# A change to a kernel

A Trainium2 kernel in Tile. Each change is traced through the code before it is run; then its result is given, and at the end why.

## The reference

~~~python
import numpy as np
import jax
import jax.numpy as jnp
def _softmax(x, axis=-1):
    return jax.nn.softmax(x, axis=axis)
def _gelu(x):
    return jax.nn.gelu(x, approximate=True)
def _silu(x):
    return jax.nn.silu(x)
def _sigmoid(x):
    return jax.nn.sigmoid(x)
def _layernorm(x, axis=-1, eps=1e-05):
    m = jnp.mean(x, axis=axis, keepdims=True)
    v = jnp.var(x, axis=axis, keepdims=True)
    return (x - m) / jnp.sqrt(v + eps)
def _scatter_add(tgt, idx, src, axis=0):
    return tgt.at[idx].add(src)
def _segment_sum(src, seg, n):
    return jax.ops.segment_sum(src, seg, n)
kernel_name = 'mk_adaln_ffn_d1_seqx_r4_50c2d7'
def setup_inputs(seed: int=0):
    np.random.seed(seed)
    _w = jnp.asarray
    def _rec_inputs():
        import jax
        import jax.numpy as jnp
        _rk = jax.random.key(seed)
        x = -1.394e-06 + 0.9999 * jax.random.normal(jax.random.fold_in(_rk, 1), (16, 256, 512), jnp.float32)
        _lenS = 256 - jax.random.randint(jax.random.fold_in(_rk, 7), (16,), 0, max(1, 256 // 4) + 1, jnp.int32)
        _lenS2 = 256 - jax.random.randint(jax.random.fold_in(_rk, 8), (16,), 0, max(1, 256 // 4) + 1, jnp.int32)
        cond_2048 = -0.00499425 + 1.0058 * jax.random.normal(jax.random.fold_in(_rk, 11), (16, 512), jnp.float32)
        return (x, cond_2048)
    x, cond_2048 = _rec_inputs()
    def _L0_cond_setup():
        import jax, jax.numpy as jnp
        import numpy as np
        B, T, D = (16, 128, 512)
        key = jax.random.key(seed)
        k0, k1, k2, k3 = jax.random.split(key, 4)
        scale = 1.0 / np.sqrt(D)
        return {'initial_state': jax.random.normal(k0, (B, D), jnp.float32), 'inputs': jax.random.normal(k1, (B, T, D), jnp.float32), 'W_ih': jax.random.normal(k2, (D, 3 * D), jnp.float32) * scale, 'W_hh': jax.random.normal(k3, (D, 3 * D), jnp.float32) * scale, 'b_ih': jnp.zeros((3 * D,), jnp.float32), 'b_hh': jnp.zeros((3 * D,), jnp.float32)}
    _L0_cond_all = _L0_cond_setup()
    _L0_cond_in = {k: v for k, v in _L0_cond_all.items() if k in ('W_ih', 'W_hh', 'b_ih', 'b_hh')}
    del _L0_cond_all
    def _L0_ffn_setup():
        import jax, jax.numpy as jnp
        import numpy as np
        NUM_EXPERTS = 16
        C = 1.0
        key = jax.random.key(seed)
        k1, k2, k3 = jax.random.split(key, 3)
        b, s, h = (4, 512, 512)
        return {'x': jax.random.normal(k1, (b, s, h), dtype=jnp.float32), 'router_w': jax.random.normal(k2, (h, NUM_EXPERTS), dtype=jnp.float32) * 0.02, 'router_b': jnp.zeros((NUM_EXPERTS,), dtype=jnp.float32), 'expert_w': jax.random.normal(k3, (h, h), dtype=jnp.float32) * 0.02, 'expert_b': jnp.zeros((h,), dtype=jnp.float32)}
    _L0_ffn_all = _L0_ffn_setup()
    _L0_ffn_in = {k: v for k, v in _L0_ffn_all.items() if k in ('router_w', 'router_b', 'expert_w', 'expert_b')}
    del _L0_ffn_all
    return {'x': x, 'cond_2048': cond_2048, 'L0_cond_W_ih': _L0_cond_in['W_ih'], 'L0_cond_W_hh': _L0_cond_in['W_hh'], 'L0_cond_b_ih': _L0_cond_in['b_ih'], 'L0_cond_b_hh': _L0_cond_in['b_hh'], 'L0_ffn_router_w': _L0_ffn_in['router_w'], 'L0_ffn_router_b': _L0_ffn_in['router_b'], 'L0_ffn_expert_w': _L0_ffn_in['expert_w'], 'L0_ffn_expert_b': _L0_ffn_in['expert_b']}
def reference(x, cond_2048, L0_cond_W_ih, L0_cond_W_hh, L0_cond_b_ih, L0_cond_b_hh, L0_ffn_router_w, L0_ffn_router_b, L0_ffn_expert_w, L0_ffn_expert_b):
    import jax
    import jax.numpy as jnp
    def _L0_cond_ref(initial_state, inputs, W_ih, W_hh, b_ih, b_hh):
        import jax, jax.numpy as jnp
        import numpy as np
        B, T, D = (16, 128, 512)
        def cell(h, x):
            gi = x @ W_ih + b_ih
            gh = h @ W_hh + b_hh
            i_r, i_z, i_n = jnp.split(gi, 3, axis=-1)
            h_r, h_z, h_n = jnp.split(gh, 3, axis=-1)
            r = jax.nn.sigmoid(i_r + h_r)
            z = jax.nn.sigmoid(i_z + h_z)
            n = jnp.tanh(i_n + r * h_n)
            h_new = (1.0 - z) * n + z * h
            return (h_new, h_new)
        xs = jnp.swapaxes(inputs, 0, 1)
        _, hs = jax.lax.scan(cell, initial_state, xs)
        return jnp.swapaxes(hs, 0, 1)
    def _L0_ffn_ref(x, router_w, router_b, expert_w, expert_b):
        import jax, jax.numpy as jnp
        import numpy as np
        NUM_EXPERTS = 16
        C = 1.0
        b, s, h = x.shape
        bs = b * s
        k = min(int(bs * C / NUM_EXPERTS), bs)
        xf = x.reshape(bs, h)
        logits = xf @ router_w + router_b
        S = jax.nn.softmax(logits, axis=-1)
        G, idx = jax.lax.top_k(S.T, k)
        tokens = xf[idx]
        out = jnp.einsum('ekh,hd->ekd', tokens, expert_w) + expert_b
        weighted = G[..., None] * out
        y = jnp.zeros((bs, h), dtype=x.dtype).at[idx.reshape(-1)].add(weighted.reshape(-1, h))
        return y.reshape(b, s, h)
    x = x + _L0_ffn_ref(_L0_cond_ref(cond_2048, x, L0_cond_W_ih, L0_cond_W_hh, L0_cond_b_ih, L0_cond_b_hh), L0_ffn_router_w, L0_ffn_router_b, L0_ffn_expert_w, L0_ffn_expert_b)
    return x
_drawn_inputs = setup_inputs
def setup_inputs(seed=0):
    import zlib
    import numpy as np
    out = dict(_drawn_inputs(seed))
    spreads = {'L0_cond_b_ih': (0.0, 0.8),
     'L0_cond_b_hh': (0.0, 0.8),
     'L0_ffn_router_b': (0.0, 0.8),
     'L0_ffn_expert_b': (0.0, 0.718)}
    factors = {'cond_2048': 8.0, 'L0_cond_W_hh': 4.561, 'L0_ffn_router_w': 3.627}
    for name, (base, spread) in spreads.items():
        noise = np.random.default_rng([zlib.crc32(name.encode()), seed]).standard_normal(out[name].shape)
        drawn = base * np.exp(spread * noise) if base else spread * noise
        out[name] = jnp.asarray(drawn.astype(out[name].dtype))
    for name, factor in factors.items():
        out[name] = (out[name] * factor).astype(out[name].dtype)
    return out
~~~

## The kernel

This version passes the check below. Parts that the changes do not touch are left out, as marked.

~~~python
from contextlib import ExitStack
import concourse.bass as bass
import concourse.tile as tile
from concourse import mybir
from concourse.masks import make_identity
from concourse._compat import with_exitstack
F32 = mybir.dt.float32
BF16 = mybir.dt.bfloat16
F16 = mybir.dt.float16
I32 = mybir.dt.int32
AF = mybir.ActivationFunctionType
ALU = mybir.AluOpType
AX = mybir.AxisListType
@with_exitstack
def kernel_body(
    ctx: ExitStack,
    tc: tile.TileContext,
    x: bass.AP,
    cond: bass.AP,
    w_ih: bass.AP,
    w_hh: bass.AP,
    b_ih: bass.AP,
# ... lines 23 to 28 left out
):
    nc = tc.nc
    B, T, D = x.shape
    E = router_w.shape[1]
    P = 128
    QD = 32
    KC = D // P
    TG = P // B
    NG = T // TG
    TOPK = min(B * T // E, B * T)
    const = ctx.enter_context(tc.tile_pool(name="const", bufs=1))
    xs = const.tile([P, NG, D], F32, name="xs")
    ht = const.tile([P, NG, KC, P], F32, name="ht")
    HD = D // 2
    ewr = const.tile([P, KC, E + D], F32, name="ewr")
    lg = const.tile([P, E, NG], F32, name="lg")
    eb = const.tile([P, D], F32, name="eb")
    tot = const.tile([P, NG], F32, name="tot")
    QG = NG * E // P
    GH = P // E
    ident = const.tile([P, P], F32, name="ident")
    same_f = const.tile([P, P], F32, name="same_f")
    same_h = const.tile([P, P], F16, name="same_h")
    row_of = const.tile([P, GH], F32, name="row_of")
    ones_b = const.tile([P, B], F32, name="ones_b")
    zero = const.tile([P, QD], BF16, name="zero")
    nc.gpsimd.memset(zero, 0.0)
    def make_masks():
        make_identity(nc, ident)
        nc.gpsimd.memset(ones_b, 1.0)
        shift = GH.bit_length() - 1
        at = xs[:, RING - 3, 0:3].bitcast(I32)
        nc.gpsimd.iota(at[:, 0:1], pattern=[[0, 1]], base=0, channel_multiplier=1)
        nc.vector.tensor_single_scalar(at[:, 1:2], at[:, 0:1], shift, ALU.logical_shift_right)
        nc.vector.tensor_single_scalar(at[:, 2:3], at[:, 0:1], GH - 1, ALU.bitwise_and)
        at_f = xs[:, RING - 2, 0:3]
        nc.vector.tensor_copy(at_f, at)
        to_i = xs[:, RING - 2, P : 3 * P].bitcast(I32).rearrange("p (o e h) -> p o e h", o=2, h=GH)
        nc.gpsimd.iota(to_i[:, 0, :, :], pattern=[[1, E], [0, GH]], base=0, channel_multiplier=0)
        nc.gpsimd.iota(to_i[:, 1, :, :], pattern=[[0, E], [1, GH]], base=0, channel_multiplier=0)
        to = xs[:, RING - 3, P : 3 * P].rearrange("p (o n) -> p o n", o=2)
        nc.vector.tensor_copy(to, to_i.rearrange("p o e h -> p o (e h)"))
        nc.vector.tensor_scalar(same_f, to[:, 0, :], at_f[:, 1:2], None, ALU.is_equal)
        nc.vector.tensor_copy(same_h, same_f)
        nc.vector.tensor_scalar(row_of, to[:, 1, 0:GH], at_f[:, 2:3], None, ALU.is_equal)
    def begin_sums(bank):
        n = bank.shape[-1]
        for j in range(KC):
            nc.tensor.matmul(
                bank[QD * j : QD * (j + 1)],
                zero,
                zero[:, 0:E].unsqueeze(1).to_broadcast([P, n // E, E]),
                start=True,
                stop=True,
                tile_position=(0, QD * j),
            )
    early_groups = list(range(16))
    late_groups = [g for g in range(NG) if g not in early_groups]
    AHEAD = 6
    RING = NG - 5
    def wide(g):
        return ht[:, g, :, :].rearrange("p k d -> p (k d)")
    ps_m = ctx.enter_context(tc.tile_pool(name="ps_m", bufs=2, space=bass.MemoryType.PSUM))
    def late_part(g, pe, k, cols):
        for j in range(KC):
            q = slice(QD * j, QD * (j + 1))
            nc.tensor.matmul(
                pe[q, cols],
                ht[:, g, k, q],
                ewr[:, k, E:][:, cols],
                start=False,
                stop=(k == KC - 1),
                tile_position=(0, QD * j),
                skip_group_check=True,
            )
    whole, halves_d = slice(0, D), [slice(0, HD), slice(HD, D)]
    quarters = [slice(P * i, P * (i + 1)) for i in range(KC)]
    late_items = [(g, whole) for g in late_groups[:-1]] + [(late_groups[-1], half) for half in halves_d]
    late = []
# ... lines 108 to 110 left out
    def late_begin(pool):
        g, cols = late_items[len(late_done) + len(late)]
        pe = pool.tile([P, D], F32, name="pe", tag="pe")
        nc.scalar.copy(pe[:, cols], eb[:, cols])
        late.append(pe)
    def late_parts():
        for i, (g, cols) in enumerate(late_items):
            pe = late[0]
            for k in range(KC):
                for part in [cols] if gated or cols != whole else quarters:
                    late_part(g, pe, k, part)
                    if k == KC - 1 and part.stop == cols.stop:
                        if i + 2 < len(late_items):
                            late_begin(ps_m if (i + 2) % 6 < 2 else late_pool[0])
                        late.pop(0)
                        late_done.append((g, cols))
# ... lines 127 to 133 left out
    def expert_for(n):
        for _ in range(n):
            next(parts, None)
    with (
        tc.tile_pool(name="wts", bufs=1) as wts,
        tc.tile_pool(name="xa", bufs=1) as xap,
        tc.tile_pool(name="xT", bufs=2) as xtp,
        tc.tile_pool(name="gates", bufs=1) as gp,
        tc.tile_pool(name="states", bufs=1) as sp,
        tc.tile_pool(name="ps_g", bufs=1, space=bass.MemoryType.PSUM) as ps_g,
    ):
        hs = sp.tile([P, KC, 2 * TG + 1, B], F32, name="hs")
        def slot(s):
            return 1 + (s - 1) % (2 * TG) if s else 0
        wih = wts.tile([P, KC, 3, D], F32, name="wih")
        whh = wts.tile([P, KC, 3, D], F32, name="whh")
        bias = wts.tile([P, 4, P], F32, name="bias")
# ... lines 151 to 153 left out
        rb = wts.tile([P, E], F32, name="rb")
        b_raw = xs[0:2, RING - 8 : RING - 5, :]
        b_n = xs[0:1, RING - 5, :]
        c0 = xs[:, RING - 4, 0:P]
        ones = wts.tile([2, QD], F32, name="ones")
        nc.vector.memset(ones, 1.0)
        r_bank, n_bank, z_bank, x_bank0, x_bank1, l_bank = banks = [
            ps_g.tile([P, D], F32, name=f"gates{i}") for i in range(6)
        ]
        rr, hn, zz = ([bank[:, P * i : P * (i + 1)] for i in range(2)] for bank in (r_bank, n_bank, z_bank))
        lgt = l_bank[:, 0:P]
        def quadrant(j, m=QD):
            return slice(QD * j, QD * j + m)
        def columns(ap, j):
            return ap.rearrange("p (c j i) -> p j c i", j=KC, i=QD)[:, j]
        def load_rows(dst, src, form):
            rows = src.rearrange(form, c=KC)
            for h in range(2):
                ks = slice(KC // 2 * h, KC // 2 * (h + 1))
                queues[h].dma_start(out=dst[:, ks, :], in_=rows[:, ks, :])
        xT = {}
        def load_xa(g, xa, j, qs):
            for o in range(2):
                q = QD * j + B * o
                qs[o].dma_start(
                    out=xa[q : q + B],
                    in_=x[:, g * TG + o : (g + 1) * TG : 2, j * P : (j + 1) * P],
                )
        def load_x(g, j, s):
            cols = slice(j * P, (j + 1) * P)
            nc.gpsimd.tensor_copy(xs[0:1, g, cols][:, 0:1], hs[0:1, 0, slot(s), 0:1])
            nc.sync.dma_start(out=xs[:, g, cols], in_=x[:, g * TG : (g + 1) * TG, cols])
        def new_xa():
            return xap.tile([P, TG // 2, P], F32, name="xa")
        def turn_x(g, xa, pairs=slice(0, TG // 2)):
            if g not in xT:
                xT[g] = xtp.tile([P, TG // 2, P], F32, name="xt")
            nc.vector.transpose(
                xT[g][:, pairs, :].rearrange("p q (c r) -> p q c r", c=KC),
                xa[:, pairs, :].rearrange("p q (i c) -> p q c i", c=KC),
            )
        queues = (nc.sync, nc.scalar)
        ET = mybir.EngineType
        xa0, xa1, xa2 = (xs[:, RING - 11 + i, :].rearrange("p (q d) -> p q d", d=P) for i in range(3))
        with tc.manual_schedule(engines={ET.SP, ET.Activation, ET.Pool}):
            def load_gates(dst, src, gates, form):
                for i, gate in gates:
                    load_rows(dst[:, :, i, :], src[:, gate * D : (gate + 1) * D], form)
            load_gates(wih, w_ih, [(0, 0), (1, 2)], "(p c) n -> p c n")
            for j in range(KC):
                load_xa(0, xa0, j, (queues[j // 2], queues[j // 2]))
            load_gates(wih, w_ih, [(2, 1)], "(p c) n -> p c n")
            load_gates(whh, w_hh, [(0, 0), (2, 2), (1, 1)], "(c p) n -> p c n")
            for dst, src in (
                (b_raw[0:1], b_ih.rearrange("(o g d) -> o g d", o=1, d=D)),
                (b_raw[1:2], b_hh.rearrange("(o g d) -> o g d", o=1, d=D)),
                (b_n, b_hh[2 * D :].rearrange("(o d) -> o d", o=1)),
            ):
                nc.gpsimd.dma_start(out=dst, in_=src)
            for j in range(KC):
                load_xa(1, xa1, j, (nc.gpsimd, nc.gpsimd))
            nc.gpsimd.memset(c0, 0.0)
            for j in range(KC):
                nc.gpsimd.dma_start(
                    out=c0[QD * j : QD * j + B, :].rearrange("b (c i) -> b c i", c=KC), in_=columns(cond, j)
                )
            for j in range(KC):
                load_xa(2, xa2, j, (nc.sync, nc.sync))
            nc.sync.dma_start(out=ewr[:, :, E:], in_=expert_w.rearrange("(c p) n -> p c n", c=KC))
            nc.sync.dma_start(out=ewr[:, :, 0:E], in_=router_w.rearrange("(c p) n -> p c n", c=KC))
            nc.gpsimd.dma_start(out=rb, in_=router_b.rearrange("(o e) -> o e", o=1).to_broadcast([P, E]))
            nc.sync.dma_start(out=eb, in_=expert_b.rearrange("(o d) -> o d", o=1).to_broadcast([P, D]))
        def biases(bank):
            for i, rows in enumerate((b_raw[:, 0, :], b_raw[0:1, 2, :], b_raw[:, 1, :], b_n)):
                for j in range(KC):
                    nc.tensor.matmul(
                        bank[quadrant(j), P * i : P * (i + 1)],
                        ones[0 : rows.shape[0]],
                        columns(rows, j),
                        start=(i == 0),
                        stop=True,
                        tile_position=(0, QD * j),
                        skip_group_check=True,
                    )
        turned = gp.tile([P, P], F32, name="nT")
        def of_step(ap, odd):
            return ap.rearrange("p (c q b) -> p c q b", q=2, b=B)[:, :, odd, :]
        def gather(g):
            n = TG - 1 if g == NG - 1 else TG
            at = slot(g * TG + 1)
            for k in range(KC):
                nc.gpsimd.tensor_copy(
                    ht[:, g, k, :].rearrange("p (b t) -> p b t", t=TG)[:, :, 0:n],
                    hs[:, k, at : at + n, :].rearrange("p t b -> p b t"),
                )
        def logits(pl, ks, groups=range(KC), t=slice(0, TG)):
            by_t = lambda ap: ap.rearrange("p (b t) -> p b t", t=TG)[:, :, t]
            for k in ks:
                for g in groups:
                    q = quadrant(g % KC, E)
                    n = slice(0, P) if t == slice(0, TG) else None
                    nc.tensor.matmul(
                        pl[q, n] if n else by_t(pl[q]),
                        ewr[:, k, 0:E],
                        ht[:, g, k, n] if n else by_t(ht[:, g, k, :]),
                        start=False,
                        stop=(k == KC - 1),
                        tile_position=(0, QD * (g % KC)),
                        skip_group_check=True,
                    )
        def last_logits(pl):
            j = KC - 1
            for k in range(KC):
                nc.tensor.matmul(
                    pl[quadrant(j, E)].rearrange("p (b t) -> p b t", t=TG)[:, :, TG - 1],
                    ewr[:, k, 0:E],
                    hs[:, k, slot(T), :],
                    start=False,
                    stop=(k == KC - 1),
                    tile_position=(0, QD * j),
                    skip_group_check=True,
                )
                if k == KC // 2 - 1:
                    expert_for(1)
        def less_max(h, pl):
            l = gp.tile([P, KC, QD], F32, name="l")
            nc.vector.transpose(l.rearrange("p c e -> p (c e)"), pl)
            nc.vector.tensor_tensor(
                l[:, :, 0:E], l[:, :, 0:E], rb.unsqueeze(1).to_broadcast([P, KC, E]), ALU.add
            )
            mx = gp.tile([P, KC], F32, name="mx")
            nc.vector.tensor_reduce(mx, l[:, :, 0:E], AX.X, ALU.max)
            nc.vector.tensor_tensor(
                lg[:, :, KC * h : KC * (h + 1)],
                l[:, :, 0:E].rearrange("p c e -> p e c"),
                mx.unsqueeze(1).to_broadcast([P, E, KC]),
                ALU.subtract,
            )
        def softmax(gs, stage):
            w = lg[:, :, gs]
            if stage == 0:
                nc.scalar.activation(w, w, AF.Exp)
            elif stage == 1:
                nc.vector.tensor_reduce(tot[:, gs], w.rearrange("p e g -> p g e"), AX.X, ALU.add)
            elif stage == 2:
                nc.vector.reciprocal(tot[:, gs], tot[:, gs])
            else:
                n = gs.stop - gs.start
                nc.vector.tensor_tensor(w, w, tot[:, gs].unsqueeze(1).to_broadcast([P, E, n]), ALU.mult)
        pes = {}
        def expert_begin(g):
            pes[g] = ps_m.tile([P, D], F32, name="pe", tag="pe")
            nc.scalar.copy(pes[g], eb)
        def expert(g, unit):
            quarter, k = divmod(unit, KC)
            at = P * quarter
            for j in range(KC):
                nc.tensor.matmul(
                    pes[g][quadrant(j), at : at + P],
                    ht[:, g, k, quadrant(j)],
                    ewr[:, k, E + P * quarter : E + P * (quarter + 1)],
                    start=False,
                    stop=(k == KC - 1),
                    tile_position=(0, QD * j),
                    skip_group_check=True,
                )
        def expert_done(g, half):
            d = slice(HD * half, HD * (half + 1))
            to = xs[:, RING - 1, :] if g == 0 else wide(g)
            nc.vector.tensor_copy(to[:, d], pes[g][:, d])
        def preset_first(p):
            nc.scalar.copy(rr[p % 2], ring[:, p % AHEAD, 0, :])
        def preset_rest(p):
            nc.scalar.copy(hn[p % 2], bias[:, 3, :])
            if p % (KC * TG // 2) == TG + 1:
                nc.scalar.copy(
                    lgt.rearrange("p (c e) -> p c e", e=QD),
                    zero.unsqueeze(1).to_broadcast([P, KC, QD]),
                )
            nc.scalar.copy(zz[p % 2], ring[:, p % AHEAD, 2, :])
        def x_part(p, k, bank, gates=slice(0, 3), start=True):
            g, pair = divmod(p, TG // 2)
            lhs = xT[g][:, pair, QD * k : QD * (k + 1)]
            at = slice(P * gates.start, P * gates.stop)
            for j in range(KC):
                nc.tensor.matmul(
                    bank[quadrant(j), at],
                    lhs,
                    columns(wih[:, k, gates, :].rearrange("p g d -> p (g d)"), j),
                    start=start and k == 0,
                    stop=(k == KC - 1),
                    tile_position=(0, QD * j),
                    skip_group_check=True,
                )
        def x_done(p, bank):
            nc.vector.tensor_tensor(
                ring[:, p % AHEAD, :, :], bank[:, 0 : 3 * P].rearrange("p (g d) -> p g d", d=P), bias[:, 0:3, :], ALU.add
            )
        def h_part(s, gate, ks):
            p, odd = divmod(s, 2)
            m = QD if odd else B
            dst, gate_ = {"r": (rr[p % 2], 0), "z": (zz[p % 2], 1), "n": (hn[p % 2], 2)}[gate]
            for k in ks:
                lhs = hs[:, k, slot(s) - odd : slot(s) + 1, :].rearrange("p t b -> p (t b)")
                for j in range(KC):
                    nc.tensor.matmul(
                        dst[quadrant(j, m)],
                        lhs,
                        columns(whh[:, k, gate_, :], j),
                        start=False,
                        stop=(k == KC - 1),
                        tile_position=(0, QD * j),
                        skip_group_check=True,
                    )
        idles = [ps_m.tile([P, D], F32, name="idle", tag="pe") for _ in range(2)]
        def keep_clock(n):
            for i in range(n):
                begin_sums(idles[i % 2])
        with tc.manual_schedule(engines={ET.PE, ET.Activation, ET.DVE}):
            for bank in banks:
                begin_sums(bank)
            keep_clock(12)
            held = (r_bank, n_bank, z_bank, x_bank0, x_bank1, l_bank)
            def x_gate(p, gate):
                for k in range(KC):
                    x_part(p, k, held[p], slice(gate, gate + 1), start=False)
            for pair in range(AHEAD):
                turn_x(pair // (TG // 2), (xa0, xa1)[pair // (TG // 2)], slice(pair % (TG // 2), pair % (TG // 2) + 1))
            for pairs, gate in (
                ((0, 1), 0), ((0, 1), 1), ((2, 3), 0), ((2, 3), 1), ((0, 1), 2), ((2, 3), 2),
            ):
                for p in pairs:
                    x_gate(p, gate)
                if pairs == (2, 3) and gate == 0:
                    b_bank = idles[0]
                    biases(b_bank)
                    nc.vector.tensor_copy(bias, b_bank.rearrange("p (g d) -> p g d", d=P))
                if gate == 2:
                    for p in pairs:
                        x_done(p, held[p])
            nc.vector.transpose(turned, c0)
            nc.vector.tensor_copy(hs[:, :, 0, :], of_step(turned, 0))
            preset_first(0)
            preset_rest(0)
            for p in (4, 5):
                for k in range(KC):
                    x_part(p, k, held[p], start=False)
                x_done(p, held[p])
            turn_x(1, xa1, slice(2, TG // 2))
        make_masks()
        xa_next = xa2
        first, second = range(KC // 2), range(KC // 2, KC)
        with tc.manual_schedule(engines={ET.PE, ET.Activation, ET.DVE, ET.Pool, ET.SP}):
            seen = gp.tile([1, 8], F32, name="seen")
            units = [(g, unit) for g in early_groups for unit in range(16)]
            n_units = len(units)
            done = []
            for s in range(T):
                p, odd = divmod(s, 2)
                g, c = divmod(s, TG)
                for ks in (first, second):
# ... lines 415 to 417 left out
                r = gp.tile([P, P], F32, name=f"r{odd}")
                nc.scalar.activation(r, rr[p % 2], AF.Sigmoid)
                if not odd and p < T // 2 - 1:
                    preset_first(p + 1)
                nc.vector.tensor_copy(seen[0:1, s % 8 : s % 8 + 1], r[0:1, 0:1])
                if g and c == 0:
                    gather(g - 1)
                x_for = p + AHEAD if p + AHEAD < T // 2 else None
                x_bank = (x_bank0, x_bank1)[p % 2]
                if x_for:
                    for k in second if odd else first:
                        x_part(x_for, k, x_bank)
                apart = g and g % KC == 0 and c < 2
                taken = done.pop(0) if done else None
                if apart:
                    logits(lgt, (2 * c, 2 * c + 1), range(g - KC, g))
                else:
                    due = (min(s, T - 2 * AHEAD) - TG + 1) * 6 // 7 + 6 * max(s - (T - 2 * AHEAD) + 1, 0)
                    while units and n_units - len(units) < due:
                        g_, unit = units.pop(0)
                        expert(g_, unit)
                        if unit == 15:
                            done += [(g_, 0), (g_, 1)]
                            break
                if s == T - 2:
                    logits(lgt, range(KC), range(NG - KC, NG - 1))
                if s == T - 1:
                    logits(lgt, range(KC), range(NG - 1, NG), slice(0, TG - 1))
                if s == T - 2:
                    begin_sums(x_bank0)
                    begin_sums(x_bank1)
                if s >= T - 2:
                    expert_for(4)
                halves = [
                    (half, slice(QD * ks[0], QD * (ks[-1] + 1)), slice(ks[0], ks[-1] + 1))
                    for half, ks in enumerate((first, second))
                ]
                t, nT, zT = (
                    [gp.tile([P, P // 2], F32, name=f"{name}{half}") for half in range(2)]
                    for name in (f"t{odd}", "nT", "zT")
                )
                u, v = (
                    [gp.tile([P, KC // 2, B], F32, name=f"{name}{half}") for half in range(2)]
                    for name in ("u", "v")
                )
                zs = gp.tile([P, P], F32, name=f"zs{odd}")
                for half, cols, ks in halves:
                    nc.vector.tensor_tensor(t[half], r[:, cols], hn[p % 2][:, cols], ALU.mult)
                for half, cols, ks in halves:
                    nc.vector.tensor_tensor(t[half], t[half], ring[:, p % AHEAD, 1, cols], ALU.add)
                for half, cols, ks in halves:
                    nc.scalar.activation(t[half], t[half], AF.Tanh)
                nc.scalar.activation(zs, zz[p % 2], AF.Sigmoid)
                if not odd and p < T // 2 - 1:
                    preset_rest(p + 1)
                def turn_n(half):
                    nc.vector.transpose(nT[half], t[half])
                def turn_z(half):
                    nc.vector.transpose(zT[half], zs[:, halves[half][1]])
                def less_n(half):
                    nc.vector.tensor_tensor(
                        u[half], hs[:, halves[half][2], slot(s), :], of_step(nT[half], odd), ALU.subtract
                    )
                def by_z(half):
                    nc.vector.tensor_tensor(v[half], u[half], of_step(zT[half], odd), ALU.mult)
                def plus_n(half):
                    nc.vector.tensor_tensor(
                        hs[:, halves[half][2], slot(s + 1), :], v[half], of_step(nT[half], odd), ALU.add
                    )
                for f, half in (
                    (turn_n, 0), (turn_n, 1), (less_n, 0), (turn_z, 0), (less_n, 1),
                    (by_z, 0), (plus_n, 0), (turn_z, 1), (by_z, 1), (plus_n, 1),
                ):
                    f(half)
                if odd and x_for:
                    x_done(x_for, x_bank)
                if s == 1:
                    turn_x(2, xa2)
                if apart and odd:
                    less_max(g // KC - 1, lgt)
                    if g == KC:
                        nc.gpsimd.tensor_copy(wide(0), xs[:, RING - 1, :])
                if taken:
                    expert_done(*taken)
                if units and units[0][1] == 0 and units[0][0] not in pes and s >= TG - 1:
                    expert_begin(units[0][0])
                gx, cx = divmod(s + 2 * AHEAD, TG)
                if cx == 3 and gx + 1 < NG:
                    turn_x(gx + 1, xa_next)
                if c >= KC:
                    if g < RING:
                        load_x(g, c - KC, s)
                if cx >= KC and gx + 2 < NG:
                    if cx == KC:
                        xa_next = new_xa()
                    j = cx - KC
                    nc.gpsimd.tensor_copy(xa_next[quadrant(j), 0, 0:1], hs[quadrant(j), 0, slot(s), 0:1])
                    load_xa(gx + 2, xa_next, j, (nc.sync, nc.sync))
                if s == T - 2:
                    gather(NG - 1)
                if s in (T - 3, T - 1):
                    late_begin(ps_m)
            last_logits(lgt)
            nc.vector.tensor_copy(
                ht[:, NG - 1, :, :].rearrange("p k (b t) -> p k b t", t=TG)[:, :, :, TG - 1], hs[:, :, slot(T), :]
            )
            for g in range(RING, NG):
                nc.sync.dma_start(out=xs[:, g, :], in_=x[:, g * TG : (g + 1) * TG, :])
            expert_for(6)
            old, new = slice(0, NG - KC), slice(NG - KC, NG)
            softmax(old, 0)
            less_max(NG // KC - 1, lgt)
            softmax(old, 1)
            softmax(new, 0)
# ... lines 532 to 536 left out
    with (
        tc.tile_pool(name="route", bufs=1) as rt,
        tc.tile_pool(name="work", bufs=2) as wk,
        tc.tile_pool(name="ps_s", bufs=1, space=bass.MemoryType.PSUM) as ps_s,
        tc.tile_pool(name="ps_n", bufs=1, space=bass.MemoryType.PSUM) as ps_n,
        tc.tile_pool(name="ps_e", bufs=4, space=bass.MemoryType.PSUM) as ps_e,
    ):
        late_pool.append(ps_e)
        sT = rt.tile([P, QG * P], F32, name="sT")
        ge = rt.tile([P, QG * P], BF16, name="ge")
        at_least = rt.tile([P, QG * P], F32, name="at_least")
        by_row = lambda ap: ap.rearrange("p (q b t) -> p b q t", q=QG, b=B)
        by_step = lambda ap: ap.rearrange("p b (q t) -> p b q t", q=QG)
        def count(at, name):
            cnt = wk.tile([P, 1], F16, name=name)
            with nc.allow_low_precision("whole numbers up to a row's length, exact in float16"):
                nc.vector.tensor_scalar(
                    ge, sT, at.bitcast(F32), None, ALU.is_ge, ALU.add, accum_out=cnt
                )
            return cnt
        def by_bits(known, high, low, counts, meanwhile):
            below = (1 << low) - 1
            cand = wk.tile([P, 1], I32, name="cand")
            nc.vector.memset(cand, known | 1 << high)
            for bit in range(high, low - 1, -1):
# ... lines 562 to 565 left out
                off = wk.tile([P, 1], I32, name="off")
                nc.vector.tensor_scalar(off, n, float(TOPK), float(1 << bit), ALU.is_lt, ALU.mult)
                nxt = wk.tile([P, 1], I32, name="cand")
# ... lines 569 to 577 left out
        def above(counts):
            n = counts.shape[-1]
            too_few = rt.tile([P, n], F32, name="too_few")
            nc.vector.tensor_copy(too_few, counts)
            nc.vector.scalar_tensor_tensor(too_few, too_few, float(TOPK), too_few, ALU.is_lt, ALU.mult)
            room = rt.tile([P, 1], F32, name="room")
            nc.vector.tensor_reduce(room, too_few, AX.X, ALU.max)
            nc.vector.tensor_scalar(room, room, -1.0, float(TOPK), ALU.mult, ALU.add)
            return room
        def sum_weights(q, pg):
            nc.tensor.matmul(pg[:, q, :], at_least[:, q * P : (q + 1) * P], row_of, start=True, stop=True)
        def gate_of(pg):
            gate = rt.tile([P, NG], F32, name="gate")
            nc.vector.tensor_copy(
                gate.rearrange("p (h q) -> p h q", q=QG), pg.rearrange("p q h -> p h q")
            )
            return gate
        def store(g, sums, gate, cols=whole):
            nc.vector.scalar_tensor_tensor(
                xs[:, g, cols], sums[:, cols], gate[:, g : g + 1], xs[:, g, cols], ALU.mult, ALU.add
            )
            nc.sync.dma_start(out=out[:, g * TG : (g + 1) * TG, cols], in_=xs[:, g, cols])
        HIGH, LOW, KNOWN = 27, 13, 3 << 28
        NTOP = 8
        flag = rt.tile([1, 1], I32, name="flag")
        order = rt.tile([P, NTOP], F32, name="order")
        for i in range(NTOP):
            nc.gpsimd.memset(order[:, i : i + 1], float(i + 1))
        with tc.manual_schedule(engines={ET.PE, ET.Activation, ET.DVE}):
            bank = ps_s.tile([P, D], F32, name="bank", tag="s")
# ... lines 608 to 610 left out
            ps_last = ps_n.tile([P, P], F32, name="ps_last", tag="n")
# ... lines 612 to 622 left out
            most = rt.tile([P, NTOP], F32, name="most")
            nc.vector.max(out=most, in_=at_least)
            spread = rt.tile([P, GH, NTOP], F32, name="spread")
# ... lines 626 to 632 left out
            all_most = ps_n.tile([P, GH * NTOP], F32, name="all_most", tag="n")
# ... lines 634 to 637 left out
            kth = rt.tile([P, 1], F32, name="kth")
# ... lines 639 to 650 left out
            for i, (g, cols) in enumerate(items):
# ... lines 652 to 654 left out
                if step == 1:
                    n = ps_n.tile([P, 1], F32, name="n", tag="n")
                    nc.tensor.matmul(n, same_h, cnt, start=True, stop=True)
                elif step == 2:
                    n_wrong = ps_n.tile([1, 1], F32, name="n_wrong", tag="n")
# ... lines 660 to 663 left out
                elif step == 1:
                    wrong = wk.tile([P, 1], F16, name="wrong")
# ... lines 666 to 669 left out
        with tc.If(again > 0):
            before_f = rt.tile([P, P], F32, name="before_f")
            of_row = rt.tile([P, 1], F32, name="of_row")
            steps = rt.tile([P, GH], F32, name="steps")
# ... lines 674 to 681 left out
            keep = rt.tile([P, B, QG * TG], F32, name="keep")
# ... lines 683 to 688 left out
            eq = rt.tile([P, B, QG * TG], F32, name="eq")
            nc.vector.tensor_scalar(by_step(eq), by_row(sT), kth, None, ALU.is_equal)
            rank = rt.tile([P, B, QG * TG], F32, name="rank")
# ... lines 692 to 699 left out
            row = rt.tile([P, B], F32, name="row")
            nc.vector.tensor_scalar(row, rank[:, :, QG * TG - 1], -1.0, None, ALU.mult)
            upto = rt.tile([P, B], F32, name="upto")
            nc.vector.tensor_tensor_scan(upto, ones_b, row, 0.0, ALU.mult, ALU.add)
            nc.vector.tensor_tensor(upto, upto, row, ALU.subtract)
            n_first = ps_n.tile([P, B], F32, name="n_first", tag="n")
# ... lines 706 to 709 left out
            last = rt.tile([P, B], F32, name="last")
# ... lines 711 to 720 left out
            for g in range(NG):
                sums = wide(g)
                if (g, 0) in late_sums:
                    sums = ps_e.tile([P, D], F32, name="pe", tag="pe")
# ... lines 725 to 728 left out
_INS = [
# ... lines 730 to 732 left out
_OUTS = [((16, 256, 512), "float32")]
def kernel(**inputs):
# ... lines 735 to 741 left out
    for name in _INS:
        a = _np.ascontiguousarray(inputs[name])
        arrays[f"in_{name}_dram"] = a
        args.append(nc.dram_tensor(f"in_{name}_dram", a.shape, _mybir.dt.from_np(a.dtype), kind="ExternalInput").ap())
    for i, (shape, dtype) in enumerate(_OUTS):
        dt = _mybir.dt.from_np(_np.dtype(dtype))
        args.append(nc.dram_tensor(f"out_{i}_dram", shape, dt, kind="ExternalOutput").ap())
# ... lines 749 to 754 left out
~~~

## The check

Each version is built for the chip and then run in the instruction-level simulator with its race detector on. The run must end, and the outputs must be finite and agree with the reference within bounds. A version can fail by a data race, a semaphore race, a deadlock, NaN or inf, wrong values, a read of memory that it has not written, or a refusal by the build. The simulator fills memory that was never written with NaN and refuses most reads of bytes that still belong to an earlier tile. Tile gives a tile its slot at its first write; tiles of one tag take their slots in the order in which the code first writes them, while other ready work may be reordered; a deadlock over slots is found when the kernel is built.

## Change 1, to the kernel above

~~~diff
--- before.py
+++ after.py
@@ -82,7 +82,7 @@
                 stop=True,
                 tile_position=(0, QD * j),
             )
-    early_groups = list(range(16))
+    early_groups = list(range(15))
     late_groups = [g for g in range(NG) if g not in early_groups]
     AHEAD = 6
     RING = NG - 5
@@ -194,31 +194,47 @@
             )
         queues = (nc.sync, nc.scalar)
         ET = mybir.EngineType
+        dummy = gp.tile([1, 1], F32, name="dummy")
         xa0, xa1, xa2 = (xs[:, RING - 11 + i, :].rearrange("p (q d) -> p q d", d=P) for i in range(3))
         with tc.manual_schedule(engines={ET.SP, ET.Activation, ET.Pool}):
             def load_gates(dst, src, gates, form):
                 for i, gate in gates:
                     load_rows(dst[:, :, i, :], src[:, gate * D : (gate + 1) * D], form)
-            load_gates(wih, w_ih, [(0, 0), (1, 2)], "(p c) n -> p c n")
+            def load_pair(g, xa, i, queue, j):
+                at = g * TG + 2 * i
+                queue.dma_start(
+                    out=xa[quadrant(j), i, :], in_=x[:, at : at + 2, j * P : (j + 1) * P].rearrange("b o d -> o b d")
+                )
+            def load_rest(g, xa, i, queue):
+                for j in range(KC):
+                    for o in range(2):
+                        q = QD * j + B * o
+                        queue.dma_start(
+                            out=xa[q : q + B, i:, :],
+                            in_=x[:, g * TG + 2 * i + o : (g + 1) * TG : 2, j * P : (j + 1) * P],
+                        )
             for j in range(KC):
-                load_xa(0, xa0, j, (queues[j // 2], queues[j // 2]))
-            load_gates(wih, w_ih, [(2, 1)], "(p c) n -> p c n")
-            load_gates(whh, w_hh, [(0, 0), (2, 2), (1, 1)], "(c p) n -> p c n")
+                load_pair(0, xa0, 0, queues[j % 2], j)
+            for dst, src, form in ((wih, w_ih, "(p c) n -> p c n"), (whh, w_hh, "(c p) n -> p c n")):
+                load_gates(dst, src, [(0, 0), (1, 2), (2, 1)] if dst is wih else [(0, 0), (2, 2), (1, 1)], form)
+            nc.scalar.activation(dummy, ones[0:1, 0:1], AF.Sigmoid)
+            load_rest(0, xa0, 1, nc.gpsimd)
             for dst, src in (
                 (b_raw[0:1], b_ih.rearrange("(o g d) -> o g d", o=1, d=D)),
                 (b_raw[1:2], b_hh.rearrange("(o g d) -> o g d", o=1, d=D)),
                 (b_n, b_hh[2 * D :].rearrange("(o d) -> o d", o=1)),
             ):
                 nc.gpsimd.dma_start(out=dst, in_=src)
-            for j in range(KC):
-                load_xa(1, xa1, j, (nc.gpsimd, nc.gpsimd))
             nc.gpsimd.memset(c0, 0.0)
             for j in range(KC):
                 nc.gpsimd.dma_start(
                     out=c0[QD * j : QD * j + B, :].rearrange("b (c i) -> b c i", c=KC), in_=columns(cond, j)
                 )
             for j in range(KC):
-                load_xa(2, xa2, j, (nc.sync, nc.sync))
+                load_pair(1, xa1, 0, nc.gpsimd, j)
+            load_rest(1, xa1, 1, nc.sync)
+            for j in range(KC):
+                load_xa(2, xa2, j, (nc.gpsimd, nc.gpsimd))
             nc.sync.dma_start(out=ewr[:, :, E:], in_=expert_w.rearrange("(c p) n -> p c n", c=KC))
             nc.sync.dma_start(out=ewr[:, :, 0:E], in_=router_w.rearrange("(c p) n -> p c n", c=KC))
             nc.gpsimd.dma_start(out=rb, in_=router_b.rearrange("(o e) -> o e", o=1).to_broadcast([P, E]))
@@ -230,7 +246,7 @@
                         bank[quadrant(j), P * i : P * (i + 1)],
                         ones[0 : rows.shape[0]],
                         columns(rows, j),
-                        start=(i == 0),
+                        start=False,
                         stop=True,
                         tile_position=(0, QD * j),
                         skip_group_check=True,
@@ -238,14 +254,13 @@
         turned = gp.tile([P, P], F32, name="nT")
         def of_step(ap, odd):
             return ap.rearrange("p (c q b) -> p c q b", q=2, b=B)[:, :, odd, :]
-        def gather(g):
+        def gather(g, k):
             n = TG - 1 if g == NG - 1 else TG
             at = slot(g * TG + 1)
-            for k in range(KC):
-                nc.gpsimd.tensor_copy(
-                    ht[:, g, k, :].rearrange("p (b t) -> p b t", t=TG)[:, :, 0:n],
-                    hs[:, k, at : at + n, :].rearrange("p t b -> p b t"),
-                )
+            nc.scalar.copy(
+                ht[:, g, k, :].rearrange("p (b t) -> p b t", t=TG)[:, :, 0:n],
+                hs[:, k, at : at + n, :].rearrange("p t b -> p b t"),
+            )
         def logits(pl, ks, groups=range(KC), t=slice(0, TG)):
             by_t = lambda ap: ap.rearrange("p (b t) -> p b t", t=TG)[:, :, t]
             for k in ks:
@@ -372,34 +387,39 @@
         with tc.manual_schedule(engines={ET.PE, ET.Activation, ET.DVE}):
             for bank in banks:
                 begin_sums(bank)
-            keep_clock(12)
-            held = (r_bank, n_bank, z_bank, x_bank0, x_bank1, l_bank)
-            def x_gate(p, gate):
-                for k in range(KC):
-                    x_part(p, k, held[p], slice(gate, gate + 1), start=False)
-            for pair in range(AHEAD):
-                turn_x(pair // (TG // 2), (xa0, xa1)[pair // (TG // 2)], slice(pair % (TG // 2), pair % (TG // 2) + 1))
-            for pairs, gate in (
-                ((0, 1), 0), ((0, 1), 1), ((2, 3), 0), ((2, 3), 1), ((0, 1), 2), ((2, 3), 2),
-            ):
-                for p in pairs:
-                    x_gate(p, gate)
-                if pairs == (2, 3) and gate == 0:
-                    b_bank = idles[0]
-                    biases(b_bank)
-                    nc.vector.tensor_copy(bias, b_bank.rearrange("p (g d) -> p g d", d=P))
-                if gate == 2:
-                    for p in pairs:
-                        x_done(p, held[p])
-            nc.vector.transpose(turned, c0)
-            nc.vector.tensor_copy(hs[:, :, 0, :], of_step(turned, 0))
-            preset_first(0)
-            preset_rest(0)
-            for p in (4, 5):
-                for k in range(KC):
-                    x_part(p, k, held[p], start=False)
+            keep_clock(20)
+            held = (r_bank, n_bank, z_bank, x_bank0, x_bank1)
+            def x_gates(p, *gates):
+                for gate in gates:
+                    for k in range(KC):
+                        x_part(p, k, held[p], slice(gate, gate + 1), start=False)
+            def turn_pair(p):
+                turn_x(p // (TG // 2), (xa0, xa1)[p // (TG // 2)], slice(p % (TG // 2), p % (TG // 2) + 1))
+            turn_pair(0)
+            x_gates(0, 0)
+            turn_pair(1)
+            turn_pair(2)
+            turn_pair(3)
+            x_gates(0, 1)
+            x_gates(1, 0, 1)
+            x_gates(0, 2)
+            x_gates(1, 2)
+            biases(l_bank)
+            nc.vector.tensor_copy(bias, l_bank.rearrange("p (g d) -> p g d", d=P))
+            x_done(0, held[0])
+            x_done(1, held[1])
+            for p in (2, 3):
+                x_gates(p, 0, 1, 2)
                 x_done(p, held[p])
-            turn_x(1, xa1, slice(2, TG // 2))
+                if p == 2:
+                    nc.vector.transpose(turned, c0)
+                    nc.vector.tensor_copy(hs[:, :, 0, :], of_step(turned, 0))
+                    preset_first(0)
+                    preset_rest(0)
+            turn_pair(4)
+            x_gates(4, 0, 1, 2)
+            x_done(4, held[4])
+            turn_x(1, xa1, slice(1, TG // 2))
         make_masks()
         xa_next = xa2
         first, second = range(KC // 2), range(KC // 2, KC)
@@ -420,25 +440,24 @@
                 if not odd and p < T // 2 - 1:
                     preset_first(p + 1)
                 nc.vector.tensor_copy(seen[0:1, s % 8 : s % 8 + 1], r[0:1, 0:1])
-                if g and c == 0:
-                    gather(g - 1)
                 x_for = p + AHEAD if p + AHEAD < T // 2 else None
                 x_bank = (x_bank0, x_bank1)[p % 2]
                 if x_for:
                     for k in second if odd else first:
                         x_part(x_for, k, x_bank)
-                apart = g and g % KC == 0 and c < 2
-                taken = done.pop(0) if done else None
+                if odd and s < TG:
+                    x_part(AHEAD - 1, s // 2, idles[0])
+                apart = g and g % KC == 0 and c in (KC, KC + 1)
+                taken = done.pop(0) if done and not (x_for and (odd or c in (0, 6))) else None
                 if apart:
-                    logits(lgt, (2 * c, 2 * c + 1), range(g - KC, g))
+                    logits(lgt, (2 * (c - KC), 2 * (c - KC) + 1), range(g - KC, g))
                 else:
-                    due = (min(s, T - 2 * AHEAD) - TG + 1) * 6 // 7 + 6 * max(s - (T - 2 * AHEAD) + 1, 0)
-                    while units and n_units - len(units) < due:
+                    due = (min(s, T - 2 * AHEAD) - TG - 2) * 168 // 226 + 6 * max(s - (T - 2 * AHEAD) + 1, 0)
+                    while units and n_units - len(units) < due and units[0][0] in pes:
                         g_, unit = units.pop(0)
                         expert(g_, unit)
                         if unit == 15:
                             done += [(g_, 0), (g_, 1)]
-                            break
                 if s == T - 2:
                     logits(lgt, range(KC), range(NG - KC, NG - 1))
                 if s == T - 1:
@@ -470,6 +489,8 @@
                 nc.scalar.activation(zs, zz[p % 2], AF.Sigmoid)
                 if not odd and p < T // 2 - 1:
                     preset_rest(p + 1)
+                if g and c < KC:
+                    gather(g - 1, c)
                 def turn_n(half):
                     nc.vector.transpose(nT[half], t[half])
                 def turn_z(half):
@@ -491,19 +512,23 @@
                     f(half)
                 if odd and x_for:
                     x_done(x_for, x_bank)
-                if s == 1:
-                    turn_x(2, xa2)
+                if s == TG - 1:
+                    x_done(AHEAD - 1, idles[0])
                 if apart and odd:
                     less_max(g // KC - 1, lgt)
                     if g == KC:
                         nc.gpsimd.tensor_copy(wide(0), xs[:, RING - 1, :])
                 if taken:
                     expert_done(*taken)
-                if units and units[0][1] == 0 and units[0][0] not in pes and s >= TG - 1:
-                    expert_begin(units[0][0])
+                if s >= TG and not done and len(pes) < len(early_groups):
+                    g_ = early_groups[len(pes)]
+                    if not units or units[0][0] not in pes or units[0] == (g_ - 1, 8) or units[0][0] == g_ - 1 and units[0][1] > 8:
+                        expert_begin(g_)
                 gx, cx = divmod(s + 2 * AHEAD, TG)
-                if cx == 3 and gx + 1 < NG:
-                    turn_x(gx + 1, xa_next)
+                if s in (2, 4):
+                    turn_x(2, xa2, slice(s - 2, s))
+                elif cx in (2, 4) and s and gx + 1 < NG:
+                    turn_x(gx + 1, xa_next, slice(cx - 2, cx))
                 if c >= KC:
                     if g < RING:
                         load_x(g, c - KC, s)
@@ -514,7 +539,8 @@
                     nc.gpsimd.tensor_copy(xa_next[quadrant(j), 0, 0:1], hs[quadrant(j), 0, slot(s), 0:1])
                     load_xa(gx + 2, xa_next, j, (nc.sync, nc.sync))
                 if s == T - 2:
-                    gather(NG - 1)
+                    for k in range(KC):
+                        gather(NG - 1, k)
                 if s in (T - 3, T - 1):
                     late_begin(ps_m)
             last_logits(lgt)
~~~

### Trace

**1. The hunks.**
- `early_groups` becomes 15 groups. `n_units` is 240, and `late_items` has 16 + 2 = 18 entries.
- Loads: `load_pair` and `load_rest` replace `load_xa` for groups 0 and 1. A `dummy` Sigmoid is added.
- `biases` now uses `start=False`, into `l_bank`.
- `gather(g, k)` moves from Pool to ScalarE.
- Prologue: pairs 0 to 4 use five banks. Pair 5 moves into the loop, in `idles[0]` (pool `ps_m`, tag `pe`, two slots).
- Loop: new `apart`, `taken` and `due`, with the `break` removed.
- `gather`, `expert_begin` and the `turn_x` halves are re-timed.

Constants: T=256, TG=8, NG=32, KC=4, RING=27, AHEAD=6.

**2. Loads.** `load_pair` writes `xa[quadrant(j), i, :]`, 32 partitions by 128, from `"b o d -> o b d"`, [2,16,128]. Is the order right? The old form put step parity o at `QD * j + B * o`, with b inside it, which is the same order. The grouped shape is the kind `load_x` also uses ([128,128] from [16,8,128]). `load_rest` with i=1 fills pairs 1 to 3, [16,3,128] on both sides. `dummy` reads `ones`, set by `nc.vector.memset(ones, 1.0)`; nothing reads `dummy`. Closed.

**3. Prologue banks.** Does `start=False` in `biases` find zeros? `begin_sums(bank)` covers `l_bank` over all 512 columns and four quadrants, leaving zeros with written bits set, so the bias sums are right. `lgt` later needs zeros: `preset_rest` writes them when `p % 16 == 9`, at s=16, and the first logits come at s=36. Pairs 0 to 4 use r, n, z, x0 and x1. `x_done(2, z_bank)` is written before `preset_rest(0)` overwrites `zz[0]`, and `x_done(0)` and `x_done(1)` come earlier still. Closed.

**4. Ring entry 5.** `x_done(AHEAD - 1, idles[0])` runs at s=7. `preset_first(5)` is written at s=8 (p=4), after it. Entry 11 refills that slot at p=5. Closed.

**5. The xT slots.** `xtp` has two. At s=6, cx=2 and gx=2, so `turn_x(3, ...)` first writes `xT[3]` in the slot of `xT[1]`. `xT[1]` is still read by `x_part(5, 3, idles[0])` at s=7. Does this lock? VectorE waits there, after `plus_n` of s=6 has already been issued. The PE work of s=7 needs that state, earlier ScalarE presets and `xT[2]` (turned at s=2 and s=4). None of it needs a VectorE instruction behind the turn, so there is a stall but no cycle in the printed lines. At s=8 the second half is turned before `xa_next = new_xa()`. Closed.

**6. gather and logits.** At s=8g+c with c=0..3, column block k=c of group g-1 is copied. States live in 16 ring slots; state 8(g-1)+1 is overwritten at step 8g+8, after 8g+3. Logits for four groups run at c=4 and 5, for example s=36 and 37, after all blocks. The last group is gathered at s=254 after `plus_n`, giving states 249 to 255. Closed.

**7. Written bits of `idles[0]`.** `x_part(AHEAD - 1, s // 2, idles[0])` keeps the default `start=True`. At s=1, k=0, each of the four matmuls covers columns 0:384 of its quadrant. The Trainium skill's PSUM page states that a first matmul clears the bits of the whole 2 KiB bank over the written quadrants, and sets them only on its columns. Columns 384:512 are therefore left clear; `keep_clock(20)` set them earlier.

Does anything set them again? The parts for k=1..3 also stop at column 384. `expert_begin` uses `nc.scalar.copy(pes[g], eb)`, and the same page says ScalarE writes do not set the bits. `begin_sums` at s=254 covers only `x_bank0` and `x_bank1`.

`pes[0]` and `pes[1]` take the two `ps_m` slots. In the one that was `idles[0]`, quarter 3 with k=0 and `start=False` meets clear bits and overwrites `eb`; k=1..3 then add. One group of 128 tokens loses `expert_b` in columns 384:512. The bias has spread 0.718, so after gating the errors are finite and large. The old use of this bank, `biases`, ended with all 512 columns set, so the loss is new.

**8. The expert schedule at the end.** `due = (min(s,244) - 10) * 168 // 226 + 6 * max(s - 243, 0)`.
- s=12: 1. Group 0 is complete in `ht` since s=11.
- s=32: 22·168//226 = 16, so group 0 finishes. It is taken at s=34 and 36, because odd steps with `x_for` are barred. The copy to `wide(0)` at s=37 follows both.
- s=244: 173 + 6 = 179. s=254: 173 + 66 = 239. s=255: 245.

The 240th unit, (14, 15), needs `due` of 240, so it cannot issue before s=255. The old formula reached 256 at s=252 (203 + 54), leaving s=253 and 254 for the two `expert_done` calls.

Are the slots available? Group 12 finishes at s=249 and is taken at 250 and 251; `pes[13]` begins at 251. Group 13 runs at 252 and is taken at 253 and 254; `pes[14]` begins at 254. All 16 units of group 14 issue at s=255.

**9. Who evacuates group 14?** At s=255, `taken = done.pop(0) if done else None` comes before the unit loop, when `done` is empty. The loop then adds `(14, 0)` and `(14, 1)`, and T ends. The printed lines after the loop run `last_logits`, loads, `expert_for(6)` and softmax calls, with no pop of `done`. Lines 532 to 536 are left out and cannot be checked. On the printed lines `wide(14)` keeps the transposed states, and the stores would scale those instead of the expert product. That error is finite too.

Could the second `late_begin(ps_m)` at s=255 lock? The slots hold the first late tile and `pes[14]`. The last printed accessor of `pes[14]` is a matmul already queued, so the slot comes free.

**10. Late items.** 18 items alternate pools by `(i + 2) % 6 < 2`; the parts of `late_parts` left out are not judged.

**11. Weighing.** No race, build refusal or lock follows from the printed lines. Step 7 is met first and holds on every schedule: a whole-bank clear followed by a three-quarter write, then a ScalarE seed. Step 9 adds a second source of wrong values, subject to five unseen lines. Both give finite wrong numbers. The forecast is an ended run whose output disagrees with the reference.

Verdict before the run: it gives wrong values (chance of passing: 6 in 100).

### Result

The version gave wrong values.

~~~text
output 0 (16, 256, 512): relative error 2.905e-01 (under 2e-2 is asked for); farthest at (2, 115, 77): 28.119672775268555 for -0.632143497467041
~~~

## Trying a fix

Step 9: t = 115 of (2, 115, 77) lies in group 115 // 8 = 14, never evacuated, so `done` must be drained before `late_begin(ps_m)`. Column 77 is outside step 7's range; its cleared bits in `idles[0]` are mended too, with `start=False` on the existing zeros.

~~~diff
--- before.py
+++ after.py
@@ -447,5 +447,5 @@
                         x_part(x_for, k, x_bank)
                 if odd and s < TG:
-                    x_part(AHEAD - 1, s // 2, idles[0])
+                    x_part(AHEAD - 1, s // 2, idles[0], start=False)
                 apart = g and g % KC == 0 and c in (KC, KC + 1)
                 taken = done.pop(0) if done and not (x_for and (odd or c in (0, 6))) else None
@@ -521,4 +521,7 @@
                 if taken:
                     expert_done(*taken)
+                if s == T - 1:
+                    while done:
+                        expert_done(*done.pop(0))
                 if s >= TG and not done and len(pes) < len(early_groups):
                     g_ = early_groups[len(pes)]
~~~

Group 14's 16 units issue at s=255, and both halves are now copied before the second late tile claims that slot, so no wait cycle appears. `keep_clock(20)` leaves zeros with set bits in all of `idles[0]`; accumulating there keeps pair 5 right and all 512 bits set. The remaining risk is the left-out late-item code, which now handles 18 items, and lines 532 to 536. A pass is likely. Chance of passing: 88 in 100.

The patched version passed the check.

The run confirms the two hunks together; neither was tested alone, and the patched version was not run on a chip. The patch cures both faults. It gives up spreading group 14's two copies over separate trips. A schedule that issues the last unit by s=253, with no earlier half still waiting in `done`, would leave the two ordinary turns and need no added loop. That would need `pes[14]` begun earlier too, since here it begins only at s=254.

## Why change 1 failed

A work queue popped at most once per trip, before that trip's units are issued, with no drain at the end, needs its last item issued at least two trips before the last one when that item adds two halves, and earlier if other halves still wait. Nothing enforces this: it is program logic, and the error would harm a chip equally. The old pace supplied it.

The second fault's rule is from the Trainium skill's PSUM page: a matmul without `first_mm` adds only where the written bit is set, and a ScalarE seed sets none. Earlier, `biases` wrote the whole bank before the seed; the page's rule holds for a chip too.

The trace in hindsight. The forecast was right. Step 9 reaches the fault that the message shows, on the counts of step 8. The recount agrees, including `pes[13]` at s=251 and `pes[14]` at s=254.

Step 11 put step 7 first; the farthest element belongs to step 9. Step 7's fault stands in the code, but this message does not show it. The patched version has neither.

Step 9 quotes the `taken` line as it stood before the change; the new line adds a bar for some trips with `x_for` (odd ones and those with c in (0, 6)), and at s=255 `done` is empty, so it yields None as well. Step 9 was left open on lines 532 to 536; the element in group 14 and the pass with an added drain settle that doubt. The failing run ended, which also settles the slot doubts of steps 5 and 9. Step 10 judged no left-out line.

To carry over. When a paced work queue is re-timed, compute the pace at the last trips and check that the final item is both issued and evacuated, in the loop or by a drain, before its result is used. When a bank is reused for a narrower group with `start=True`, check which columns lose their written bits before a ScalarE seed relies on them.
